# A change to a kernel

A Trainium2 kernel in raw Bass. Each change is traced through the code before it is run; then its result is given, and at the end why.

## The inputs

From the reference program:

~~~python
kernel_name = 'mk_gps_d2_gnn_r16_cf0e25'
~~~

The reference program's inputs, by name, type and shape:

~~~text
x: float32 [3125, 256]
src: int32 [100000]
dst: int32 [100000]
edge_weight: float32 [100000]
L0_gnn_eps: float32 [1]
L0_gnn_W1: float32 [256, 512]
L0_gnn_b1: float32 [512]
L0_gnn_W2: float32 [512, 256]
L0_gnn_b2: float32 [256]
L0_gnn_gamma: float32 [256]
L0_gnn_beta: float32 [256]
L0_mix_t: float32 [4]
L0_mix_w_qkv: float32 [256, 384]
L0_mix_mem_kv: float32 [2, 4, 32, 4]
L0_mix_w_out: float32 [128, 256]
L0_mix_b_out: float32 [256]
L0_mix_g_out: float32 [256]
L0_mix_g_pre: float32 [256]
L0_ffn_Wg: float32 [8, 256]
L0_ffn_bg: float32 [8]
L0_ffn_W1: float32 [8, 1024, 256]
L0_ffn_b1: float32 [8, 1024]
L0_ffn_W2: float32 [8, 256, 1024]
L0_ffn_b2: float32 [8, 256]
L1_gnn_W1: float32 [256, 256]
L1_gnn_b1: float32 [256]
L1_gnn_W2: float32 [256, 256]
L1_gnn_b2: float32 [256]
L1_mix_w_qkv: float32 [1536, 256]
L1_mix_w_out: float32 [256, 512]
L1_mix_b_out: float32 [256]
L1_ffn_Wr: float32 [256, 8]
L1_ffn_W1s: float32 [256, 1024]
L1_ffn_b1s: float32 [1024]
L1_ffn_W2s: float32 [1024, 256]
L1_ffn_b2s: float32 [256]
L1_ffn_W1p: float32 [8, 256, 1024]
L1_ffn_b1p: float32 [8, 1024]
L1_ffn_W2p: float32 [8, 1024, 256]
L1_ffn_b2p: float32 [8, 256]
~~~

## The kernel

This version passes the check below. Parts that the changes do not touch are left out, as marked.

~~~python
from contextlib import ExitStack
import concourse.bass as bass
from concourse import mybir
F32 = mybir.dt.float32
I32 = mybir.dt.int32
BF16 = mybir.dt.bfloat16
F32R = mybir.dt.float32r
ALU = mybir.AluOpType
ACT = mybir.ActivationFunctionType
AX = mybir.AxisListType.X
AXY = mybir.AxisListType.XY
N = 3125
D = 256
T = 25
G = 7
NP = T * 128
# ... lines 17 to 28 left out
NSLOT = 32
# ... lines 30 to 57 left out
def program(nc, ctx, a, out):
    at, sems = {}, {}
    def S(name):
        if name not in sems:
            sems[name] = ctx.enter_context(nc.semaphore(name))
        return sems[name]
# ... lines 64 to 78 left out
    XT = sb("XT", [128, 2, NP])
# ... lines 80 to 126 left out
    B = [b[:, :] for b in bankt]
# ... lines 128 to 150 left out
    def keys(t, o):
        return t[:, o:o + WINDOWS].bitcast(BF16).rearrange("p (w two) -> p w two", two=2)
    lo2, key2 = keys(DR, 1600), keys(DR, 0)
# ... lines 154 to 318 left out
    def keys_act(e):
        for f in range(FILLS):
            e.wait_ge(S("keyT"), f + 1)
            e.copy(lo2[:, windows_of(f), :], twice(fill_of(f))).then_inc(S("lo16"), 1)
# ... lines 323 to 335 left out
    def highs_act(e, f):
        e.wait_ge(S("keyT"), 2 * FILLS + f + 1)
        e.copy(parts2[f][:, :, 0, :], twice(part_of(f))).then_inc(S("lo16"), 1)
    def dve_step(f, k):
        return FILLS + 4 * (f // 2) + 2 * k + f % 2 + 1
    def act_step(f, k):
        return FILLS + 6 * (f // 2) + 2 * k + f % 2 + 1
    def rest_of(f):
        o = windows_of(f)
        return left[f][:, 0:o.stop - o.start]
    def first_rest_dve(e, f):
        e.wait_ge(S("lo16"), act_step(f, 0))
        e.tensor_tensor(rest_of(f), part_of(f), parts2[f][:, :, 0, 0], ALU.subtract).then_inc(S("key16"), 1)
    def mids_act(e, f):
        e.wait_ge(S("key16"), dve_step(f, 0))
        e.copy(parts2[f][:, :, 1, :], twice(rest_of(f))).then_inc(S("lo16"), 1)
    def second_rest_dve(e, f):
        e.wait_ge(S("lo16"), act_step(f, 1))
        e.tensor_tensor(rest_of(f), rest_of(f), parts2[f][:, :, 1, 0], ALU.subtract).then_inc(S("key16"), 1)
    def lows_act(e, f):
        e.wait_ge(S("key16"), dve_step(f, 1))
        e.copy(parts2[f][:, :, 2, :], twice(rest_of(f))).then_inc(S("lo16"), 1)
    st6 = small[:, 100:250].rearrange("p (t k) -> p t k", k=6)
    mv = small[:, 250:300].rearrange("p (t k) -> p t k", k=2)
    rstd = small[:, 300:325]
    nbias = small[:, 350:375]
    PAIRS = (T + 1) // 2
    def pair(p):
        return 2 * p, min(2, T - 2 * p)
    def add_pe(e, k, p, ready):
        t0, n = pair(p)
        ready(t0, n)
        if p >= 2:
            e.wait_ge(S("xadd"), PAIRS * (k // 2) + p - 1)
        for j in range(n):
            for c in range(2):
                t = e.transpose(B[4 + p % 2][:, j * D + c * 128:j * D + (c + 1) * 128],
                                (XT, H)[k // 2][:, c, (t0 + j) * 128:(t0 + j + 1) * 128], ident)
        t.then_inc(S("addT"), 1)
    def add_dve(e, k, p):
        t0, n = pair(p)
        e.wait_ge(S("addT"), PAIRS * (k // 2) + p + 1)
        e.tensor_tensor(X[:, t0:t0 + n, :], X[:, t0:t0 + n, :],
                        B[4 + p % 2][:, 0:n * D].rearrange("p (t d) -> p t d", d=D), ALU.add).then_inc(S("xadd"), 1)
        e.wait_ge(S("xadd"), PAIRS * (k // 2) + p + 1)
    def normed(k, g):
        return (2 * T + G) * k + 2 * (normed_tiles(k, g)[-1] + 1) + g + 1
    def statistics_dve(e, k, g, ready):
        ts = normed_tiles(k, g)
        n = normed(k, g) - 1 - 2 * len(ts)
        for t in ts:
            ready(t)
            e.bn_stats(st6[:, t, :], X[:, t, :]).then_inc(S("norm"), 1)
        for j, t in enumerate(ts):
            e.wait_ge(S("norm"), n + j + 1)
            e.bn_aggr(mv[:, t, :], st6[:, t, :]).then_inc(S("norm"), 1)
        e.wait_ge(S("norm"), n + 2 * len(ts))
    def norm_dve(e, k, ready, spare=None):
        for g in range(G):
            ts, i = normed_tiles(k, g), G * k + g + 1
            o = slice(ts[0], ts[-1] + 1)
            statistics_dve(e, k, g, ready)
            e.tensor_scalar(rstd[:, o], mv[:, o, 1], 1.0, 1e-5, ALU.mult, ALU.add).then_inc(S("var"), 1)
            e.wait_ge(S("std"), i)
            e.reciprocal(rstd[:, o], rstd[:, o]).then_inc(S("norm"), 1)
            e.wait_ge(S("norm"), normed(k, g))
            e.scalar_tensor_tensor(nbias[:, o], mv[:, o, 0], -1.0, rstd[:, o], ALU.mult, ALU.mult).then_inc(S("nb"), 1)
            if g:
                turn_dve(e, k, g - 1)
            if spare is not None:
                spare(g)
        turn_dve(e, k, G - 1)
    def norm_act(e, k, spare=None):
        for g in range(G):
            ts, i = normed_tiles(k, g), G * k + g + 1
            o = slice(ts[0], ts[-1] + 1)
            e.wait_ge(S("var"), i)
            e.sqrt(rstd[:, o], rstd[:, o]).then_inc(S("std"), 1)
            e.wait_ge(S("nb"), i)
            for t in ts:
                e.activation(XN[:, t, :], X[:, t, :], ACT.Identity, scale=rstd[:, t:t + 1],
                             bias=nbias[:, t:t + 1]).then_inc(S("xn"), 1)
            if g:
                turn_act(e, k, g - 1)
# ... lines 420 to 429 stand in the diff
                if c == 0:
                    e.wait_ge(S("xn"), T * k + t + 1)
                m = e.transpose(bk[:, j * 128:(j + 1) * 128], XN[:, t, c * 128:(c + 1) * 128], ident)
            m.then_inc(S("xT"), 1)
    BOTH = {1: (3, 4, 5, 6)}
# ... lines 435 to 450 stand in the diff
        for t in normed_tiles(k, g):
            for c in range(2):
                m = e.matmul(B[7][:, t * 8:t * 8 + 128].rearrange("p (r k) -> p r k", k=8), XT[:, c, t * 128:(t + 1) * 128],
                             wg[k // 2][:, c, :].unsqueeze(1).to_broadcast([128, 16, 8]),
                             start=(c == 0), stop=(c == 1), skip_group_check=True)
        if g == G - 1:
            m.then_inc(S("score"), 1)
    def warm_pe(e, bank, n):
        for _ in range(n):
            e.matmul(B[bank][:, 0:128], ident, tri, start=True, stop=True)
    def norm_pe(e, k, ready=None):
        for g in range(G):
            if ready is not None:
                for p in range(2 * g, min(2 * g + 2, PAIRS)):
                    add_pe(e, k, p, ready)
# ... lines 466 to 472 stand in the diff
        if ready is not None:
            scores_pe(e, k, G - 2)
            scores_pe(e, k, G - 1)
    def x_added(e, k):
        def ready(t):
            if t == 0 and k == 1:
                e.wait_ge(S("x_re"), 80)
            if t % 2 == 0:
                add_dve(e, k, t // 2)
        return ready
    def x_back(e):
        def ready(t):
            if t in BACK:
                e.wait_ge(S(f"sp{BACK.index(t)}"), 16)
        return ready
    class Group:
        def __init__(self, wide, base, space, n):
            self.wide, self.base, self.space, self.n = wide, base, space, n
        def rows_of_blocks(self, k):
            o = self.base + k * self.space
            return self.wide[:, o:o + (128 + k) * self.n].rearrange("p (t c) -> p t c", c=128 + k)
        def q(self):
            return self.rows_of_blocks(0)
        def k(self, n):
            return self.rows_of_blocks(1)[:, 0:n, 0:128]
        def one(self):
            return self.rows_of_blocks(2)[:, :, 128:129]
        def tile(self, i, k):
            o = self.base + k * self.space + (128 + k) * i
            return self.wide[:, o:o + 128 + (k == 2)]
        def qkv(self, i):
            o, s = self.base + 128 * i, self.space + i
            return self.wide[:, o:o + 3 * s].rearrange("p (k c) -> p k c", c=s)[:, :, 0:128]
    wide_r1 = nc.alloc_sbuf_tensor_at("wide_r1", [128, 4096], F32, offset=at["R1"])
    sections = [Group(wide_wb, 0, 2838, 22), Group(wide_r1, 2048, 388, 3)]
    QT = [sections[t // 22].tile(t % 22, 0) for t in range(T)]
    KT = [sections[t // 22].tile(t % 22, 1) for t in range(T)]
    VT = [sections[t // 22].tile(t % 22, 2) for t in range(T)]
    groups = [(sections[0].q()[:, 0:11, :], sections[0].k(22)[:, 0:11, :], 0, 11),
              (sections[0].q()[:, 11:22, :], sections[0].k(22)[:, 11:22, :], 11, 11),
              (sections[1].q(), sections[1].k(3), 22, 3)]
    sd = small[:, 300:350].rearrange("p (k t) -> p k t", k=2)
    rs = small[:, 832:857]
    grow = small[:, 325:350]
    qm, qd = small[:, 375:475], small[:, 475:575]
    km, kb, kmore = small[:, 575:703], small[:, 704:832], small[:, 100:228]
    k2 = small[:, 904:906]
    s2, r2 = small[:, 906:931], small[:, 931:956]
    cwo = yob[1][:, 0, :]
    qt = [SC[:, i, :] for i in range(2)]
    junk = [yob[0][:, 0, :], yob[0][:, 1, :], yob[1][:, 1, :], SC[:, 2, 0:D]]
    LENGTHS = {2: slice(0, 12), 4: slice(12, 20), 6: slice(20, T)}
    M0P_KMAX, M0P_KALL, M0P_CTX, M0P_MASKED, M0P_CWO = range(5)
    M0A_PLACES, M0A_KEXP, M0A_MEM = WG - COUNTED, WG - COUNTED + 1, WG - COUNTED + 5
    M0V_W, M0V_RS, M0V_GROW, M0V_REL, M0V_KMAX, M0V_DIAG, M0V_KSUB, M0V_MEM, M0V_MASKED, M0V_CTX, M0V_CWO = (
        0, 2, 5, 6, 7, 8, 9, 13, 14, 15, 16)
    HEAD_SCALE = 32 ** -0.5
    def rows_of(t):
        return 128 if t < T - 1 else LAST
    def full_of(t0, n):
        return n if t0 + n < T else n - 1
    def qk_bank(t):
        return B[4 + t % 4]
    def out_bank(t):
        return B[2 + 2 * (t // 4 % 2) + t % 4 // 2]
    def out_of(t):
        return out_bank(t)[:, t % 2 * D:(t % 2 + 1) * D]
    def tiles_evacuated(g):
        return range(4 * (g - 2), T if g == G - 1 else 4 * (g - 1)) if g >= 2 else range(0)
    def first_norm_dve(e, c):
        for g in range(G):
            ts, i = tiles_of(g), g + 1
            o = slice(ts[0], ts[-1] + 1)
            if g == 0:
                e.wait_ge(S("x_in0"), 16)
                e.wait_ge(S("set"), 4)
            if g == 3:
                e.wait_ge(S("x_in1"), 32)
            statistics_dve(e, 0, g, lambda t: None)
            c.add(e.tensor_scalar(sd[:, 1, o], mv[:, o, 1], 1.0, None, ALU.mult))
# ... lines 553 to 615 left out
    def first_products_pe(e, g):
        if g == 0:
            e.wait_ge(S("mix0_dve"), M0V_W + 2)
        e.wait_ge(S("xt0"), g + 1)
        e.wait_ge(S("xt1"), g + 1)
        for t in tiles_of(g):
            if t >= 4:
                e.wait_ge(S("qkv"), t - 3)
            e.matmul(qk_bank(t)[:, 0:384], XT[:, 0, t * 128:(t + 1) * 128], gw[:, 0, :], start=True, stop=False)
            e.matmul(qk_bank(t)[:, 0:384], XT[:, 1, t * 128:(t + 1) * 128], gw[:, 1, :], start=False, stop=True).then_inc(S("qk"), 1)
    def mix0_pe(e):
# ... lines 627 to 630 left out
        warm_pe(e, 2, 24)
# ... lines 632 to 644 left out
        for j in range(G + 1):
            if j < G:
# ... lines 647 to 651 left out
                for k, t in enumerate(tiles_of(j)):
# ... lines 653 to 661 left out
    def outs_pe(e, j):
# ... lines 663 to 665 left out
        for k, t in enumerate(tiles_of(j)):
# ... lines 667 to 677 left out
    def mix0_act(e):
# ... lines 679 to 684 left out
        for i, (_, k, t0, n) in enumerate(groups):
# ... lines 686 to 694 left out
        for j in range(G + 1):
            if j < G:
# ... lines 697 to 700 left out
                e.copy(qt[j % 2][:, 0:n], B[j % 2][:, 0:n]).then_inc(S("qt"), 1)
# ... lines 702 to 852 left out
    def hots_pe(e, n):
# ... lines 854 to 856 left out
        for w in octets(n):
            bk = B[w % 4]
# ... lines 859 to 864 left out
            for q in range(4):
# ... lines 866 to 868 left out
                e.matmul(bk[:, o:o + 2 * KEYS], lo, key[:, 0:2 * KEYS], start=(q == 0), stop=False, skip_group_check=True)
                for p in (2, 3):
                    m = e.matmul(bk[:, o + KEYS:o + 2 * KEYS], lo, key[:, p * KEYS:(p + 1) * KEYS],
                                 start=False, stop=(q == 3 and p == 3), skip_group_check=True)
            m.then_inc(S("win"), 1)
    def hots_act(e, n):
        for w in octets(n):
# ... lines 876 to 885 left out
            for i, (to, name) in enumerate(((CNT, "cev"), (AWB, "wev"))):
                e.copy(to[b % 2][:, :, 8 * j:8 * j + 8].rearrange("p h (q r) -> p q h r", r=2), bank[:, :, i]).then_inc(S(name), 1)
# ... lines 888 to 906 left out
    def sums_pe(e, b, i):
        bk = B[4 + b % 2]
# ... lines 909 to 915 left out
        for h in range(T * i // 8, T * (i + 1) // 8):
            for x in (xnh, xnl):
                m = e.matmul(bk[:, 0:D], CNT[b % 2][:, h, :], x[:, h * D:(h + 1) * D],
# ... lines 919 to 921 left out
    def sums_act(e, b):
# ... lines 923 to 925 left out
        e.copy(sums[b % 2], B[4 + b % 2][:, 0:D]).then_inc(S("sev"), 1)
# ... lines 927 to 931 left out
    def sums_dve(e, b):
        n = columns_of(b)
        to = XT[:, :, 128 * b:128 * b + n]
# ... lines 935 to 943 left out
    def layer1_pe(e, q, hc):
# ... lines 945 to 953 left out
        for c in range(2):
            m = e.matmul(B[6 + hc // 2][:, hc % 2 * 256:hc % 2 * 256 + w], w1[:, c, hc * 128:(hc + 1) * 128], XT[:, c, o],
# ... lines 956 to 973 left out
    def layer2_act(e, q):
# ... lines 975 to 977 left out
        for c in range(2):
            e.activation(XT[:, c, o], B[6][:, c * 256:c * 256 + w], ACT.Identity, bias=b2c[:, c:c + 1]).then_inc(S("lay"), 1)
    def stats_dve(e, q):
        o = pair_cols(q)
        e.wait_ge(S("lay"), 6 * q + 6)
        for c in range(2):
            e.bn_stats(bst[:, c, q, :], XT[:, c, o.start:min(N, o.stop)]).then_inc(S("bst"), 1)
# ... lines 985 to 989 left out
    def layers_pe(e, b, i):
        for part, (later, at) in enumerate(PARTS_AT):
# ... lines 992 to 1004 left out
    def count_act(e):
        highs_act(e, 2)
        for b in range(T + 6):
            for i in range(8):
                if has_batch(b, i):
                    hots_act(e, 8 * b + i)
                if b == 0 and 1 <= i < 6:
                    if i == 1:
                        e.wait_ge(S("fold"), 2 * WG)
                    e.copy(xnh[:, fifth(i - 1)], xn_all[:, fifth(i - 1)]).then_inc(S("xnh"), 1)
# ... lines 1015 to 1028 left out
    def count_dve(e, d):
# ... lines 1030 to 1061 left out
        for j in range(SHARED_BANDS):
            h = XT[:, 1, fives(j)]
# ... lines 1064 to 1067 left out
    def count_pool(e):
# ... lines 1069 to 1073 left out
        with e.Else():
# ... lines 1075 to 1079 left out
            e.tensor_scalar(XT[:, :, :], XT[:, :, :], epsc, None, ALU.mult).then_inc(S("xts"), 1)
            e.wait_ge(S("xts"), 3)
            with e.Fori(0, EDGES) as i:
                s, d = ends(e, i)
                for c in range(2):
                    e.dma_start(XT[:, c, bass.ds(d, 1)], XD[bass.ds(s, 1), c * 128:(c + 1) * 128].rearrange("o p -> p o"),
# ... lines 1086 to 1128 left out
    def band_act(e, j):
        for c in range(1 if j < SHARED_BANDS else 2):
            h = XT[:, c, fives(j)]
# ... lines 1132 to 1197 left out
    def route_act(e, L):
# ... lines 1199 to 1216 left out
        e.copy(r.probT, B[7][0:2 * T + 1, 384:512]).then_inc(S("probs"), 1)
# ... lines 1218 to 1425 left out
    wbr2, xtr, drr = rounded("WB", 2 * PC, P1 + P2), rounded("XT", 2 * PC), rounded("DR", PC)
    r1r, war, scr = rounded("R1", 2 * PC), rounded("wa", PC), rounded("SC", 4 * TS)
    xt_all = XT[:, :, :].rearrange("p c n -> p (c n)")
# ... lines 1429 to 1469 left out
    def load_sp(e, L, half, u, i):
# ... lines 1471 to 1474 left out
        for k, (f, t) in enumerate(span[half]):
# ... lines 1476 to 1511 left out
    def parts_act(e, L, half, u, pieces=(0, 1)):
# ... lines 1513 to 1515 left out
        for k in pieces:
            e.wait_ge(S(f"raw{half}{k}"), 16 * (u + 1))
            if k == 0 and last is not None:
# ... lines 1519 to 1521 left out
                else:
                    e.wait_ge(S("yd"), last + 1)
            e.copy(h[:, k * HID:(k + 1) * HID], wraw[half][k][:, 0:HID]).then_inc(name, 1)
        if 1 not in pieces:
            return
        e.copy(b, wraw[half][1][:, HID:]).then_inc(name, 1)
# ... lines 1528 to 1539 left out
    def scale_act(e, L, i):
# ... lines 1541 to 1543 left out
        e.wait_ge(S("yd"), f + 1)
# ... lines 1545 to 1583 left out
    def turned_act(e, L, i):
# ... lines 1585 to 1588 left out
        e.copy(xh_, B[4]).then_inc(S("xs"), 1)
# ... lines 1590 to 1603 left out
    def second_dve(e, L, i):
# ... lines 1605 to 1610 left out
        e.tensor_tensor(yob[s % 2][:, :, :], B[5 + f % 2].rearrange("p (s d) -> p s d", s=2),
                        b2.unsqueeze(1).to_broadcast([128, 2, D]), ALU.add).then_inc(S("yd"), 1)
# ... lines 1613 to 1639 left out
    def out_dve(e, L, i):
        if_used(e, L, i, lambda: second_dve(e, L, i), lambda: owed(e, "yd", tile_of(L, i), 1))
    def first_pe(e, L, f, u, w):
# ... lines 1643 to 1645 left out
        for hp in range(4):
            if f:
                e.wait_ge(S("act1"), 4 * (f - 1) + hp + 1)
            for q in range(2):
                hc = 2 * hp + q
                for c in range(2):
                    for n, (p, x) in enumerate(((wh, xh_), (wh, xl_), (wl, xh_))):
# ... lines 1653 to 1655 left out
    def second_pe(e, L, f, u, w):
# ... lines 1657 to 1660 left out
        if f >= 2:
            e.wait_ge(S("yd"), f - 1)
        bk = B[5 + f % 2]
        for s in range(w // 128):
            for hc in range(8):
                for n, (x, p) in enumerate(((hh, wh), (hh, wl), (hl, wh))):
                    m = e.matmul(bk[:, s * D:(s + 1) * D], x[:, hc * w + s * 128:hc * w + (s + 1) * 128],
# ... lines 1668 to 1680 left out
    def slots_pe(e, L):
        turned_pe(e, L, 0)
        for i in range(NSLOT):
# ... lines 1684 to 1695 left out
            if i == 0 and L == 0:
                warm_pe(e, 5, 10)
# ... lines 1698 to 1766 left out
    def shared_x(i):
        return XT[:, :, i * TS:i * TS + shared_w(i)]
    def shared_dve(e, i):
# ... lines 1770 to 1778 left out
        e.tensor_tensor(xv, xv, b2.unsqueeze(1).to_broadcast([128, n, D]), ALU.add).then_inc(S("yd"), 1)
    def shared_sp(e, i):
        n = shared_w(i) // 128
        e.wait_ge(S("yd"), NSLOT + i + 1)
# ... lines 1783 to 1813 left out
    xth, xtl = (v.rearrange("p (c n) -> p c n", c=2) for v in (hr_[:, :], XNr[:, :]))
    kvh, kvl = (piece(wbr2, i).rearrange("p (c n) -> p c n", c=2) for i in range(2))
# ... lines 1816 to 1828 left out
    def key_bank(t):
        return B[t % 4]
    def value_bank(t):
        return B[4 + t % 3]
    def cols_of(g):
        return slice(g * 512, min((g + 1) * 512, NP))
    def key_weights_act(e):
        e.wait_ge(S("centred"), 2)
        for c in range(2):
            e.copy(kvh[:, c], wkv[:, c]).then_inc(S("high1"), 1)
    def key_weights_dve(e):
        for i in range(2):
            e.wait_ge(S("high1"), 0 + i + 1)
            e.tensor_tensor(kvl[:, i], wkv[:, i], kvh[:, i].bitcast(F32), ALU.subtract).then_inc(S("low1"), 1)
    def split_act(e, g):
        e.wait_ge(S("xt0"), 2 * G + g + 1)
        e.wait_ge(S("xt1"), 2 * G + g + 1)
        for c in range(2):
            e.copy(xth[:, c, cols_of(g)], XT[:, c, cols_of(g)]).then_inc(S("high1"), 1)
    def split_dve(e, g):
        for k in range(2):
            e.wait_ge(S("high1"), 2 + 2 * g + k + 1)
            e.tensor_tensor(xtl[:, k, cols_of(g)], XT[:, k, cols_of(g)], xth[:, k, cols_of(g)].bitcast(F32),
                            ALU.subtract).then_inc(S("low1"), 1)
    def mix1_act(e):
        for t in range(T + 2):
            if t >= 2:
                _, g8 = norms_of(t - 2)
                e.wait_ge(S("kvnorm"), t - 1)
                e.sqrt(g8, g8).then_inc(S("kvroot"), 1)
            if t >= T:
                continue
            sq = sqbuf[t % 2]
            if t >= 2:
                e.wait_ge(S("kvsum"), t - 1)
            for c2, bk in enumerate((key_bank(t), value_bank(t))):
                e.wait_ge(S("kvm"), 2 * t + c2 + 1)
                e.activation(sq[:, c2 * 512:(c2 + 1) * 512], bk, ACT.Square).then_inc(S("kvsq"), 1)
            if t >= 4:
                e.wait_ge(S("dots"), t - 3)
            e.copy(kvbuf[t % 4][:, 512:1024], value_bank(t)).then_inc(S("vals"), 1)
            if t % 4 == 0 and t + 4 < T:
                split_act(e, t // 4 + 1)
    def mix1_dve(e, c):
        for t in range(T + 2):
            if t >= 2:
                _, g8 = norms_of(t - 2)
                e.wait_ge(S("kvroot"), t - 1)
                c.add(e.reciprocal(g8, g8))
                if t >= 6:
                    e.wait_ge(S("dots"), t - 5)
                c.wait()
                e.tensor_tensor(kvbuf[(t - 2) % 4][:, 0:512].rearrange("p (g d) -> p g d", d=64),
                                key_bank(t - 2).rearrange("p (g d) -> p g d", d=64),
                                g8.unsqueeze(2).to_broadcast([128, 8, 64]), ALU.mult).then_inc(S("keys"), 1)
            if t >= T:
                continue
            v16, g8 = norms_of(t)
            if t >= 4:
                e.wait_ge(S("keys"), t - 3)
            e.wait_ge(S("kvsq"), 2 * t + 2)
            e.tensor_reduce(v16, sqbuf[t % 2].rearrange("p (g d) -> p g d", d=64), AX, ALU.add).then_inc(S("kvsum"), 1)
            e.wait_ge(S("kvsum"), t + 1)
            c.add(e.tensor_scalar(v16, v16, 1.0 / 64, 1e-5, ALU.mult, ALU.add))
            c.wait()
            e.tensor_tensor(g8, v16[:, 0:8], v16[:, 8:16], ALU.mult).then_inc(S("kvnorm"), 1)
            if t % 4 == 0 and t + 4 < T:
                split_dve(e, t // 4 + 1)
        for t in range(3):
            project_low(e, 0, t)
        e.wait_ge(S("dots"), T)
        e.scalar_tensor_tensor(bd, dt4, 1.0 / N, mask64.unsqueeze(1).to_broadcast([128, 4, 128]),
                               ALU.mult, ALU.mult).then_inc(S("mixed_dve"), 1)
        for t in range(3, 5):
            project_low(e, 0, t)
        for i in range(2):
            e.wait_ge(S("mixed_pe"), MIXP_RJ + i + 1)
            e.tensor_copy(rj[:, 2 * i:2 * i + 2, :], B[RJ_BANKS[i]].rearrange("p (j n) -> p j n", j=2)).then_inc(S("mixed_dve"), 1)
        for t in range(5, 8):
            project_low(e, 0, t)
        e.wait_ge(S("mixed_pe"), MIXP_MW + 1)
        e.tensor_copy(mw, B[MW_BANK].rearrange("p (c n) -> p c n", c=2)).then_inc(S("mixed_dve"), 1)
        biases_dve(e, c)
        for t in range(8, T):
            project_low(e, 0, t)
        for t in range(T):
            e.wait_ge(S("mixed_pe"), MIXP_OUT + t + 1)
            e.tensor_tensor(X[:, t, :], X[:, t, :], out_bank1(t)[:, 0:D], ALU.add).then_inc(S("mixed_dve"), 1)
            e.wait_ge(S("mixed_dve"), MIXV_OUT + 2 * (t + 1) - 1)
# ... lines 1918 to 1928 stand in the diff
                for j in range(4):
                    m = e.matmul(dt4[:, j, :], kb_[0:r, 512 + j * 128:512 + (j + 1) * 128], kb_[0:r, j * 128:(j + 1) * 128],
                                 start=(t == 3 and j == 0), stop=(t == T + 2), skip_group_check=True)
                m.then_inc(S("dots"), 1)
# ... lines 1933 to 1950 stand in the diff
        e.wait_ge(S("w_o"), 32)
        for j in range(4):
            m = e.matmul(B[RJ_BANKS[j // 2]][:, j % 2 * D:(j % 2 + 1) * D], bd[:, j, :], wo1[:, j, :],
                         start=(j % 2 == 0), stop=(j % 2 == 1), skip_group_check=True)
            if j % 2:
                m.then_inc(S("mixed_pe"), 1)
        for t in range(5, 8):
            project_tile_pe(e, 0, t)
        e.wait_ge(S("mixed_dve"), MIXV_RJ + 2)
        for c in range(2):
            for j in range(4):
                m = e.matmul(B[MW_BANK][:, c * D:(c + 1) * D], wq[:, j, c * 128:(c + 1) * 128], rj[:, j, :],
                             start=(c == 0 and j == 0), stop=(j == 3), skip_group_check=True)
        m.then_inc(S("mixed_pe"), 1)
        for t in range(8, T):
            project_tile_pe(e, 0, t)
        e.wait_ge(S("mixed_dve"), MIXV_MW + 1)
        for t in range(T):
            if t >= 3:
                e.wait_ge(S("mixed_dve"), MIXV_OUT + 2 * (t - 2) - 1)
            bk = out_bank1(t)
            e.matmul(bk[:, 0:D], XT[:, 0, t * 128:(t + 1) * 128], mw[:, 0, :], start=True, stop=False)
            e.matmul(bk[:, 0:D], XT[:, 1, t * 128:(t + 1) * 128], mw[:, 1, :], start=False, stop=True).then_inc(S("mixed_pe"), 1)
    b9 = small[:, 964:968].rearrange("p (k c) -> p k c", k=2)
    wbr = rounded("wb_", D)
    lows = ([war[:, i * D:(i + 1) * D] for i in range(4)] + [r1r[:, i * D:(i + 1) * D] for i in range(16)]
            + [war[:, i * D:(i + 1) * D] for i in range(4, 8)] + [wbr[:, :]])
    highs = [XNr[:, t * D:(t + 1) * D] for t in range(T)]
    cs = [SC[:, i, 0:PW] for i in range(2)]
    NW = PB * T
    def conv_source(k):
        return (XT, H)[k]
    def convolved_to(n):
        return 2 * min((n + PW - 1) // PW, PB)
    def last_in(p):
        return max(g for g in range(PB) if g % 4 == p)
    def project_tile_pe(e, k, t):
        src, bk = conv_source(k), project_bank(k, t)
        if k:
            if t >= 6:
                e.wait_ge(S("lows"), T * k + t - 5)
            else:
                e.wait_ge(S("cfree"), 2 * last_in(t // 2) + 2)
            e.wait_ge(S("conv"), convolved_to((t + 1) * 128))
        elif t >= 5:
            e.wait_ge(S("lows"), t - 4)
        elif t < 3:
            e.wait_ge(S("vals"), T - 2 + t)
        for c in range(2):
            m = e.matmul(bk[:, 0:D], src[:, c, t * 128:(t + 1) * 128], gc[k][:, c, :], start=(c == 0), stop=(c == 1))
        m.then_inc(S("proj"), 1)
    def project_act(e, k):
        e.wait_ge(S("dinv"), 1)
        for t in range(T):
            e.wait_ge(S("proj"), T * k + t + 1)
            e.activation(highs[t], project_bank(k, t)[:, 0:D], ACT.Copy, scale=dcol[:, t:t + 1]).then_inc(S("highs"), 1)
    def project_low(e, k, t):
        if t == 0:
            e.wait_ge(S("dinv"), 1)
        e.wait_ge(S("highs"), T * k + t + 1)
        e.scalar_tensor_tensor(lows[t], project_bank(k, t)[:, 0:D], dcol[:, t:t + 1], highs[t].bitcast(F32),
                               ALU.mult, ALU.subtract).then_inc(S("lows"), 1)
    def split_w(m):
        return SPLIT[m % PR][:, 0:PW], SPLIT[m % PR][:, PW:2 * PW]
    def weights_landed(m):
        return 16 * (m // PR + 1)
    def conv_sp(e, k):
        if k == 0:
            wait_aw(e)
            e.wait_ge(S("fill"), 16 * NF)
            e.wait_ge(S("settled"), 1)
        for n in range(NW):
            m = NW * k + n
            band, st = divmod(n, T)
            if m >= PR:
                e.wait_ge(S("wlow"), m - PR + 1)
            e.dma_start(RAW[m % PR], AW[st * 128:(st + 1) * 128, band * PW:(band + 1) * PW]).then_inc(S(f"ab{m % PR}"), 16)
            if k and band and st == T - 1:
                last_rows_sp(e, band - 1)
    def own_columns(n):
# ... lines 2031 to 2047 left out
    def weight_high(e, m):
# ... lines 2049 to 2053 left out
        e.copy(split_w(m)[0], RAW[m % PR]).then_inc(S("whigh"), 1)
# ... lines 2055 to 2096 left out
    def conv_pe(e, k):
        for band in range(PB):
# ... lines 2099 to 2104 left out
            for st in range(T):
# ... lines 2106 to 2110 left out
                for c in range(2):
                    o = slice(c * 128, (c + 1) * 128)
                    for i, (x, y) in enumerate(((highs, ah), (highs, al), (lows, ah))):
# ... lines 2114 to 2139 left out
    def last_add_pe(e, g):
        ts = normed_tiles(3, g)
        e.wait_ge(S("conv"), 2 * PB + 2 * (g + 1))
        if g:
            e.wait_ge(S("xadd"), PAIRS + g)
            e.wait_ge(S("xt1"), G * 3 + g)
        for j, t in enumerate(ts):
# ... lines 2147 to 2150 left out
    def last_turn_pe(e, g):
        ts = normed_tiles(3, g)
        e.wait_ge(S("xn"), T * 3 + ts[-1] + 1)
        e.wait_ge(S("xadd"), PAIRS + g + 1)
        if g:
            e.wait_ge(S("xt0"), G * 3 + g)
        for c in range(2):
            for j, t in enumerate(ts):
                m = e.transpose(B[turn_banks(g)[c]][:, j * 128:(j + 1) * 128], staged(t)[:, c * 128:(c + 1) * 128], ident)
            m.then_inc(S("xT"), 1)
    def last_scores_pe(e, g):
        e.wait_ge(S("xt0"), G * 3 + g + 1)
        e.wait_ge(S("xt1"), G * 3 + g + 1)
        for t in normed_tiles(3, g):
            for c in range(2):
                m = e.matmul(B[7][:, t * 8:t * 8 + 8], XT[:, c, t * 128:(t + 1) * 128], wg[1][:, c, :],
# ... lines 2167 to 2192 left out
    def last_moments_dve(e, g):
        ts = normed_tiles(3, g)
        n = last_done(g) + 1
        o = slice(ts[0], ts[-1] + 1)
        for j, t in enumerate(ts):
# ... lines 2198 to 2202 left out
        ts = normed_tiles(3, g)
# ... lines 2204 to 2208 left out
    def last_turn_dve(e, g):
        ts = normed_tiles(3, g)
        e.wait_ge(S("xT"), 2 * (G * 3 + g) + 2)
        e.tensor_copy(XT[:, 1, ts[0] * 128:(ts[-1] + 1) * 128], B[turn_banks(g)[1]][:, 0:len(ts) * 128]).then_inc(S("xt1"), 1)
# ... lines 2213 to 2222 left out
            last_turn_dve(e, g)
    def last_root_act(e, g):
        ts = normed_tiles(3, g)
        o = slice(ts[0], ts[-1] + 1)
        e.wait_ge(S("var"), G * 3 + g + 1)
        e.sqrt(rstd[:, o], rstd[:, o]).then_inc(S("std"), 1)
    def last_rows_act(e, g, j):
        t = BANDS[g] + j
        if j == 0:
            e.wait_ge(S("nb"), G * 3 + g + 1)
            if g >= 2:
                e.wait_ge(S("xT"), 2 * (G * 3 + g - 1))
                e.wait_ge(S("xd_out"), 160 + 16 * (g - 1))
        e.activation(staged(t), X[:, t, :], ACT.Identity, scale=rstd[:, t:t + 1],
                     bias=nbias[:, t:t + 1]).then_inc(S("xn"), 1)
    def last_turn_act(e, g):
        ts = normed_tiles(3, g)
        e.wait_ge(S("xT"), 2 * (G * 3 + g) + 1)
        e.copy(XT[:, 0, ts[0] * 128:(ts[-1] + 1) * 128], B[turn_banks(g)[0]][:, 0:len(ts) * 128]).then_inc(S("xt0"), 1)
    def last_norm_act(e, g, st):
        if st == 13:
            last_root_act(e, g)
        if 15 <= st < 15 + len(normed_tiles(3, g)):
            last_rows_act(e, g, st - 15)
        if st == 20:
            last_turn_act(e, g)
    def last_rows_sp(e, g):
        ts = normed_tiles(3, g)
        e.wait_ge(S("xn"), T * 3 + ts[-1] + 1)
        e.dma_start(XD[ts[0] * 128:(ts[-1] + 1) * 128, :].rearrange("(t p) d -> p t d", p=128),
                    staged_group(g)).then_inc(S("xd_out"), 16)
    def x_ready(e, k):
        def ready(t):
            e.wait_ge(S("xadd"), PAIRS * (k // 2) + t // 2 + 1)
        return ready
    def xn_ready(e, k):
        def ready(t):
            e.wait_ge(S("xn"), T * k + t + 1)
        return ready
    def sp_program(e):
        early_sp(e)
        e.wait_ge(S("qk"), T)
        store_sp(e, XD, XN, "xd_out", xn_ready(e, 0))
        zero_sp(e)
        late_sp(e)
        for g in range(5):
            e.wait_ge(S("xmix"), (5 * g + 4) // 2 + 1)
            e.dma_start(Y[g * 640:(g + 1) * 640, :].rearrange("(t p) d -> p t d", p=128),
                        X[:, 5 * g:5 * g + 5, :]).then_inc(S(f"x_out{g // 3}"), 16)
        weights_out_sp(e)
        reload_sp(e)
        weights_sp(e)
        store_sp(e, Y, X, "y_out", x_ready(e, 1))
        store_sp(e, XD, XN, "xd_out", xn_ready(e, 1))
        begin_sp(e, 0)
        slots_sp(e, 0)
        fetch_sp(e)
        roots_sp(e)
        e.wait_ge(S("dots"), T)
        conv_sp(e, 0)
        conv_sp(e, 1)
        e.wait_ge(S("wmm"), 2 * NW)
        load_sp(e, 1, 0, SHARED, None)
        load_sp(e, 1, 1, SHARED, None)
        last_rows_sp(e, G - 1)
        between(e, iter(()), lambda i: None, lambda: begin_sp(e, 1), lambda i: shared_sp(e, i))
        slots_sp(e, 1)
        wait_out(e)
        wait_all_added(e, 1)
    def act_program(e):
        loads_act(e)
        windows_act(e)
        first_norm_act(e)
        mix0_act(e)
        count_act(e)
        bn_act(e)
        norm_act(e, 1, lambda g: later_bands_act(e, g))
        finish(route_act(e, 0))
        parts_act(e, 0, 0, 0)
        e.wait_ge(S("slots"), 1)
# ... lines 2303 to 2309 stand in the diff
        project_act(e, 1)
        conv_act(e, 1)
        parts_act(e, 1, 0, SHARED)
        def begin():
            e.wait_ge(S("slots"), 3)
            parts_act(e, 1, 0, use_of(1, 0))
        def tile(i):
            first_act(e, 1, NSLOT + i, SHARED, shared_w(i))
            if i == 0:
                last_root_act(e, G - 1)
                parts_act(e, 1, 1, SHARED)
                for j in range(4):
                    last_rows_act(e, G - 1, j)
            if i == 1:
                last_turn_act(e, G - 1)
        between(e, route_act(e, 1), tile, begin, lambda i: None)
        slots_act(e, 1)
    def pool_program(e):
        windows_pool(e)
        degrees_pool(e)
        count_pool(e)
        e.wait_ge(S("xd_out"), 160)
        e.wait_ge(S("fill"), 16 * NF)
        gather_pool(e, 0, 0)
        slots_pool(e, 0, lambda: e.wait_ge(S("y_out"), 80))
        own_edges_pool(e, 0)
        own_edges_pool(e, 1)
        between(e, iter(()), lambda i: None, lambda: gather_pool(e, 1, 0), lambda i: None)
        slots_pool(e, 1, lambda: wait_out(e))
    def dve_program(e):
        c = Chain(e, S("chain"))
        sets_dve(e, c)
        windows_dve(e, c)
        first_norm_dve(e, c)
        mix0_dve(e, c)
        count_dve(e, c)
        norm_dve(e, 1, x_added(e, 1))
        finish(route_dve(e, 0, c))
        parts_dve(e, 0, 0, 0)
# ... lines 2349 to 2355 stand in the diff
            project_low(e, 1, t)
        conv_dve(e, 1, c)
        parts_dve(e, 1, 0, SHARED)
        halves_dve(e, shared_x(0), NSLOT, TS)
        last_add_dve(e, G - 1)
        for j in range(4):
            last_statistics_dve(e, G - 1, j)
        last_moments_dve(e, G - 1)
        steps = route_dve(e, 1, c)
        def tile(i):
            first_dve(e, 1, NSLOT + i, shared_w(i))
            if i == 0:
                last_scales_dve(e, G - 1)
                parts_dve(e, 1, 1, SHARED)
            if i == 1:
                last_turn_dve(e, G - 1)
            if i + 1 < SHT:
                halves_dve(e, shared_x(i + 1), NSLOT + i + 1, shared_w(i + 1))
        between(e, steps, tile, lambda: parts_dve(e, 1, 0, use_of(1, 0)), lambda i: shared_dve(e, i))
        slots_dve(e, 1, c)
    def pe_program(e):
        first_norm_pe(e)
        mix0_pe(e)
        count_pe(e)
        e.wait_ge(S("wev"), OCTETS)
        warm_pe(e, 0, 18)
        norm_pe(e, 1, h_scaled(e))
        warm_pe(e, 6, 26)
        finish(route_pe(e, 0))
        warm_pe(e, 6, 50)
        slots_pe(e, 0)
        warm_pe(e, 7, 50)
        norm_pe(e, 2)
        mix1_pe(e)
        conv_pe(e, 0)
        for t in range(T):
            project_tile_pe(e, 1, t)
        conv_pe(e, 1)
        warm_pe(e, 4, 14)
        last_add_pe(e, G - 1)
        warm_pe(e, 6, 14)
        def tile(i):
            first_pe(e, 1, NSLOT + i, SHARED, shared_w(i))
            if i == 0:
                warm_pe(e, 6, 8)
            if i == 1:
                last_turn_pe(e, G - 1)
        def second(i):
            second_pe(e, 1, NSLOT + i, SHARED, shared_w(i))
            if i == 0:
                last_scores_pe(e, G - 1)
        between(e, route_pe(e, 1), tile, lambda: None, second)
        slots_pe(e, 1)
    block = ctx.enter_context(nc.Block())
    @block.sync
    def _(e):
        sp_program(e)
    @block.scalar
    def _(e):
        act_program(e)
    @block.gpsimd
    def _(e):
        pool_program(e)
    @block.vector
    def _(e):
        dve_program(e)
    @block.tensor
    def _(e):
        pe_program(e)
def _layout(i):
    import numpy as np
    f = {k: np.asarray(v) for k, v in i.items()}
    def flat(v, pad):
        return np.concatenate([v, np.asarray(pad, v.dtype)])
    def pcol(v):
        return v.reshape(-1, 128).T
    def pack(w1, b1, w2, b2):
        n = w1.shape[0]
        return np.concatenate([
            w1.reshape(n, 2, 128, HID).transpose(0, 2, 1, 3).reshape(n, 128, 2 * HID),
            b1.reshape(n, 8, 128).transpose(0, 2, 1),
            w2.reshape(n, 8, 128, D).transpose(0, 2, 1, 3).reshape(n, 128, 8 * D),
            np.broadcast_to(b2[:, None, :], (n, 128, D))], axis=2)
    k = np.arange(128)
    window = np.arange(WG)[None, :] * 128 + k[:, None]
    dst = flat(f["dst"], NP + np.arange(EP - EDGES))
    src = flat(f["src"], np.full(EP - EDGES, NP - 1))
    ew = flat(f["edge_weight"], np.zeros(EP - EDGES))
    consts = np.concatenate([
        np.eye(128), k[:, None] < k[None, :], k[:, None] // 32 == k[None, :] // 32, k[:, None] // 64 == k[None, :] // 64,
        np.broadcast_to(np.arange(8), (128, 8)), (k < LAST)[:, None],
        np.broadcast_to(np.arange(NSLOT) * TS, (128, NSLOT)), np.where(window < WINDOWS, 2 * window, -10000) - 0.5,
        np.broadcast_to(k, (128, 128)),
        np.where(np.arange(T) * 128 + k[:, None] < N, np.arange(T) * 128 + k[:, None] + 1, 0), NP + 128 + k[:, None], NP + 256 + k[:, None]], axis=1).astype(np.float32)
    mem = f["L0_mix_mem_kv"].reshape(2, 128, 4)
    return {
        "x": f["x"], "src": src, "dst": dst, "ew": ew, "edges": np.stack([dst, src, ew.view(np.int32)], axis=1).reshape(-1),
        "first": dst[0:784 * 128:128],
        "consts": consts,
        "g_w1": f["L0_gnn_W1"], "g_w2": f["L0_gnn_W2"], "eps": f["L0_gnn_eps"],
        "m_wqkv": f["L0_mix_w_qkv"], "m_wout": f["L0_mix_w_out"], "m_bout": f["L0_mix_b_out"], "m_gout": f["L0_mix_g_out"],
        "m_mk": mem[0], "m_mkT": mem[0].T, "m_mvT": mem[1].T,
        "f0_wg": f["L0_ffn_Wg"].reshape(8, 2, 128).transpose(2, 1, 0).reshape(128, 16), "f0_bg": f["L0_ffn_bg"],
        "f1_wg": f["L1_ffn_Wr"].reshape(2, 128, 8).transpose(1, 0, 2).reshape(128, 16),
        "c_w1": f["L1_gnn_W1"], "c_w2": f["L1_gnn_W2"],
        "l_wq": f["L1_mix_w_qkv"][0:512], "l_wkv": f["L1_mix_w_qkv"][512:].T, "l_wout": f["L1_mix_w_out"].T,
        "l_bout": f["L1_mix_b_out"],
        "cols": np.concatenate([pcol(f["L0_gnn_b1"]), pcol(f["L0_gnn_b2"]), pcol(f["L0_gnn_gamma"]), pcol(f["L0_gnn_beta"]),
                                pcol(f["L0_mix_g_pre"]), pcol(f["L1_gnn_b1"]), pcol(f["L1_gnn_b2"])], axis=1),
        "f0_pack": pack(f["L0_ffn_W1"].transpose(0, 2, 1), f["L0_ffn_b1"], f["L0_ffn_W2"].transpose(0, 2, 1), f["L0_ffn_b2"]),
        "f1_pack": pack(np.concatenate([f["L1_ffn_W1p"], f["L1_ffn_W1s"][None]]),
                        np.concatenate([f["L1_ffn_b1p"], f["L1_ffn_b1s"][None]]),
                        np.concatenate([f["L1_ffn_W2p"], f["L1_ffn_W2s"][None]]),
                        np.concatenate([f["L1_ffn_b2p"], f["L1_ffn_b2s"][None]])),
    }
# ... lines 2471 to 2485 left out
~~~

## The check

Each version is built for the chip and then run in the instruction-level simulator with its race detector on. The run must end, and the outputs must be finite and agree with the reference within bounds. A version can fail by a data race, a semaphore race, a deadlock, NaN or inf, wrong values, a read of memory that it has not written, or a refusal by the build. The simulator fills memory that was never written with NaN and refuses most reads of bytes that still belong to an earlier tile.

## Change 1, to the kernel above

~~~diff
--- before.py
+++ after.py
@@ -420,10 +420,12 @@
             if spare is not None:
                 spare(g)
         turn_act(e, k, G - 1)
+    def turn_bank(k, g, c):
+        return B[(2, 3, 6, 7)[2 * (g % 2) + c]] if k == 2 else B[(2 * g + c) % 4]
     def turn_pe(e, k, g):
         ts = normed_tiles(k, g)
         for c in range(2):
-            bk = B[(2 * g + c) % 4]
+            bk = turn_bank(k, g, c)
             if g >= 2:
                 e.wait_ge(S(f"xt{c}"), G * k + g - 1)
             for j, t in enumerate(ts):
@@ -435,16 +437,16 @@
     def turn_act(e, k, g):
         ts = normed_tiles(k, g)
         e.wait_ge(S("xT"), 2 * (G * k + g) + 1)
-        e.copy(XT[:, 0, ts[0] * 128:(ts[-1] + 1) * 128], B[2 * g % 4][:, 0:len(ts) * 128]).then_inc(S("xt0"), 1)
+        e.copy(XT[:, 0, ts[0] * 128:(ts[-1] + 1) * 128], turn_bank(k, g, 0)[:, 0:len(ts) * 128]).then_inc(S("xt0"), 1)
         if g in BOTH.get(k, ()):
             e.wait_ge(S("xT"), 2 * (G * k + g) + 2)
-            e.copy(XT[:, 1, ts[0] * 128:(ts[-1] + 1) * 128], B[(2 * g + 1) % 4][:, 0:len(ts) * 128]).then_inc(S("xt1"), 1)
+            e.copy(XT[:, 1, ts[0] * 128:(ts[-1] + 1) * 128], turn_bank(k, g, 1)[:, 0:len(ts) * 128]).then_inc(S("xt1"), 1)
     def turn_dve(e, k, g):
         if g in BOTH.get(k, ()):
             return
         ts = normed_tiles(k, g)
         e.wait_ge(S("xT"), 2 * (G * k + g) + 2)
-        e.tensor_copy(XT[:, 1, ts[0] * 128:(ts[-1] + 1) * 128], B[(2 * g + 1) % 4][:, 0:len(ts) * 128]).then_inc(S("xt1"), 1)
+        e.tensor_copy(XT[:, 1, ts[0] * 128:(ts[-1] + 1) * 128], turn_bank(k, g, 1)[:, 0:len(ts) * 128]).then_inc(S("xt1"), 1)
     def scores_pe(e, k, g):
         e.wait_ge(S("xt0"), G * k + g + 1)
         e.wait_ge(S("xt1"), G * k + g + 1)
@@ -466,7 +468,10 @@
             if g:
                 turn_pe(e, k, g - 1)
             if ready is None:
-                warm_pe(e, 7, 6)
+                if g < 5:
+                    warm_pe(e, 5, 6)
+                else:
+                    keys_values_pe(e, g - 5)
             if ready is not None and g >= 2:
                 scores_pe(e, k, g - 2)
         turn_pe(e, k, G - 1)
@@ -1918,11 +1923,26 @@
             e.tensor_tensor(X[:, t, :], X[:, t, :], bout1, ALU.add).then_inc(S("mixed_dve"), 1)
             if t % 4 == 3 and t // 4 < PR - 1:
                 weight_low(e, t // 4)
+    EARLY = 2
+    def keys_values_pe(e, t):
+        if t == 0:
+            e.wait_ge(S("low1"), 2)
+        if t % 4 == 0:
+            e.wait_ge(S("low1"), 2 + 2 * (t // 4) + 2)
+        for c2, bk in enumerate((key_bank(t), value_bank(t))):
+            if c2 == 0 and t >= 4:
+                e.wait_ge(S("keys"), t - 3)
+            if c2 == 1 and t >= 3:
+                e.wait_ge(S("vals"), t - 2)
+            for c in range(2):
+                for n, (x, w) in enumerate(((xth, kvh), (xth, kvl), (xtl, kvh))):
+                    m = e.matmul(bk, x[:, c, t * 128:(t + 1) * 128], w[:, c, c2 * 512:(c2 + 1) * 512],
+                                 start=(c == 0 and n == 0), stop=(c == 1 and n == 2))
+            m.then_inc(S("kvm"), 1)
     def mix1_pe(e):
         e.wait_ge(S("xt0"), 3 * G)
         e.wait_ge(S("xt1"), 3 * G)
-        e.wait_ge(S("low1"), 0 + 2)
-        for t in range(T + 3):
+        for t in range(EARLY, T + 3):
             if t >= 3:
                 r, kb_ = rows_of(t - 3), kvbuf[(t - 3) % 4]
                 e.wait_ge(S("keys"), t - 2)
@@ -1933,18 +1953,7 @@
             if t >= T:
                 project_tile_pe(e, 0, t - T)
                 continue
-            if t % 4 == 0:
-                e.wait_ge(S("low1"), 2 + 2 * (t // 4) + 2)
-            for c2, bk in enumerate((key_bank(t), value_bank(t))):
-                if c2 == 0 and t >= 4:
-                    e.wait_ge(S("keys"), t - 3)
-                if c2 == 1 and t >= 3:
-                    e.wait_ge(S("vals"), t - 2)
-                for c in range(2):
-                    for n, (x, w) in enumerate(((xth, kvh), (xth, kvl), (xtl, kvh))):
-                        m = e.matmul(bk, x[:, c, t * 128:(t + 1) * 128], w[:, c, c2 * 512:(c2 + 1) * 512],
-                                     start=(c == 0 and n == 0), stop=(c == 1 and n == 2))
-                m.then_inc(S("kvm"), 1)
+            keys_values_pe(e, t)
         for t in range(3, 5):
             project_tile_pe(e, 0, t)
         e.wait_ge(S("mixed_dve"), MIXV_BD + 1)
@@ -2303,7 +2312,7 @@
         e.wait_ge(S("xd_out"), 160)
         slots_act(e, 0)
         key_weights_act(e)
-        norm_act(e, 2, lambda g: split_act(e, 0) if g == G - 1 else None)
+        norm_act(e, 2, lambda g: split_act(e, 0) if g == 4 else None)
         mix1_act(e)
         project_act(e, 0)
         conv_act(e, 0)
@@ -2349,7 +2358,7 @@
         centre_dve(e, c)
         slots_dve(e, 0, c)
         key_weights_dve(e)
-        norm_dve(e, 2, x_back(e), lambda g: split_dve(e, 0) if g == G - 1 else None)
+        norm_dve(e, 2, x_back(e), lambda g: split_dve(e, 0) if g == 4 else None)
         mix1_dve(e, c)
         conv_dve(e, 0, c)
         for t in range(T):
~~~

### Trace

1. Hunks in order.
- `turn_bank` is new. For k=2 it gives banks 2,3 on even g and 6,7 on odd g; otherwise (2g+c)%4 as before. `turn_pe`, `turn_act` and `turn_dve` all use it.
- `norm_pe` with `ready is None`: six warm matmuls move from bank 7 to bank 5 for g<5. At g=5,6 `keys_values_pe(0)` and `(1)` run instead.
- `keys_values_pe` is split out of `mix1_pe`, whose loop now starts at `EARLY = 2`. It touches `low1`, `keys`, `vals`, `kvm`, banks t%4 and 4+t%3.
- `split_act(0)` and `split_dve(0)` move from spare g=6 to spare g=4. They touch `xth` (`hr_`), `xtl` (`XNr`), `high1`, `low1`.

2. Turn banks. For k=2, g=0 gives 2,3; g=1 gives 6,7; g=2 gives 2,3 again; g=6 gives 2,3. The reuse wait is `S(f"xt{c}"), G * k + g - 1`. At g=2 it is 15, which is the evacuation of g=0 in the same banks. At g=6 it is 19, the evacuation of g=4. `BOTH` holds only k=1, so `xt0` comes from ACT and `xt1` from DVE. For k=1 the formula is unchanged. Closed by that wait.

3. Can moving the split deadlock? PE at g=5 issues `turn_pe(4)`, then waits `low1` at 2 and at 2+0+2=4. The first two increments come from `key_weights_dve`, the next two from `split_dve(0)`.
DVE reaches spare(4) after statistics, `var`, `nb` of g=4 and `turn_dve(2, 3)`. That turn waits `xT` at 2*17+2=36, which `turn_pe(3)` supplies at PE g=4. ACT reaches its own spare(4) after `xn` of group 4 and `turn_act(2, 3)`, which needs `xT` 35. `split_act(0)` waits `xt0` and `xt1` at 15, met by group 0. DVE then waits `high1` at 3 and 4. Nothing in this chain needs PE g=5, so it closes.

4. Does the earlier `xtl` write clobber `XN` rows still to be transposed? `xtl` is `XNr` viewed as (c n) with n=3200. Columns 0:512 of c=0 are words 0:512, tiles 0 and 1 of `XN`. For c=1 they are words 3200:3712, tiles 12 to 14. With four tiles per group, as `cols_of` and `split_act` imply, tile 14 lies in group 3. `turn_dve(3)` has waited for `xT` 36, after both transposes of group 3. Groups 4 to 6 use tiles 16 to 24. No overlap remains, and g=4 is the first safe place.

5. `xth` through `hr_`. ACT overwrites it after `xt0`>=15, which follows PE's group 0 transposes, issued after `slots_pe`. The Trainium skill's TensorE page says matmuls complete in program order, so earlier PE readers of that buffer are finished. `xt1`>=15 likewise puts DVE past `slots_dve`. The allocation of `hr_` is left out, but the printed users close.

6. Operands of the early products. `kvh` is written by ACT before `high1` 2, `kvl` by DVE after it, and `xth`, `xtl` before `low1` 4. PE's wait for 4 covers all of them. Tiles 0 and 1 need columns 0:256, within `cols_of(0)`.

7. Banks of the early products. t=0 uses 0 and 4; t=1 uses 1 and 5. Turns use 2,3,6,7, so there is no overlap. By g=5 PE has waited for `xn` of group 4, which follows DVE's `var` of that group and hence all DVE and ACT slot work. Then t=2 uses 2 and 6, after `mix1_pe` waits `xt0` and `xt1` at 21, so groups 5 and 6 are evacuated. t=3 uses key bank 3 and value bank 4 under `vals`>=1. `kvm` still reaches two per tile in order: 4 after the early pair, then `mix1_pe` from t=2. The dots start at t=3, still within the loop. Closed.

8. The warm matmuls on bank 5. For g=1 to 4 they follow `turn_pe(g-1)`, whose `xn` wait puts DVE past its slot work. At g=0 there is no turn before them: `if g:` is false and `ready` is None. The sequence is `slots_pe(e, 0)`, `warm_pe(e, 7, 50)`, then `warm_pe(e, 5, 6)`. `warm_pe` contains no wait.
Who last used bank 5? `second_pe` writes `bk = B[5 + f % 2]`, and `second_dve` reads `B[5 + f % 2]` into `yob`, then increments `yd`. So even tiles of layer 0 lie in bank 5.

9. Does PE learn that the last bank 5 read ended? The printed PE wait is `e.wait_ge(S("yd"), f - 1)` for f>=2. At f=2 it is 1, tile 0 read. At f=16 it is 15, tile 14 read. If f=31 is the last, it is 30: tiles 0 to 29 are read, and tile 30, in bank 5, needs 31. If the last tile used is an even one, its own read comes after its `second_pe` and no printed PE wait follows it.
With f=31 last, order could also come through the DVE halves that `second_pe(31)` consumes, if DVE makes them after `second_dve(30)`. That order is in `slots_dve`, which is left out, as is the body of `slots_pe`. The line `if i == 0 and L == 0: warm_pe(e, 5, 10)` fills a gap on the first trip only, which fits a loop where later trips put the previous tile's second layer there. In such a loop the halves of tile 31 precede the read of tile 30.

10. Was this access harmless before? The old warm matmuls at g=0 went to bank 7, which the printed slot code does not use. The first turn into a slot bank waited for `xn`, so no wait on the last `yd` was needed at the end of `slots_pe`. The change is the first to need one and adds none. The fifty matmuls on bank 7 delay PE but give no semaphore order. The Trainium skill's PSUM page says that a TensorE write and a VectorE read on one bank × quadrant collide and are not arbitrated by the hardware, so a semaphore is required by bank.

11. Weighing. The split move, the turn banks, the early products and the counts all close. The open fault is the g=0 warm write to bank 5 against DVE's last `second_dve` read of that bank, ordered by no printed line. It is met before anything else in the changed code. Left-out lines in `slots_pe` or `slots_dve` could still order it, so a pass stays possible. The forecast is a data race on bank 5.

Verdict before the run: it fails with a data race (chance of passing: 42 in 100).

### Result

The version failed with a data race.

~~~text
PsumBankConflict: PSUM bank conflict (core 0): PE WRITE(bank5) and the earlier DVE READ(bank5) both use PSUM bank 5, partitions 0-31, and nothing orders them: the earlier instruction is DVE instruction #1531 and engine PE is only synchronized with DVE instructions through #1527.
Prior Instruction I-15941 : DVE TensorTensor wait:S[late0]>=64 out=[dt.float32@yo0_set:[[512, 128], [1, 512]]] in=[dt.float32@bank5_set:[[512, 128], [1, 512]], dt.float32@rows_set:[[776, 128], [0, 2], [1, 256]]] op=AluOpType.add  update:S[yd]++1
Current Instruction I-31294 :  PE Matmult out=[dt.float32@bank5_set:[[512, 128], [1, 128]]] in=[dt.float32@CB_set+128:[[721, 128], [1, 128]], dt.float32@CB_set:[[721, 128], [1, 128]]] start_tensor_calc=True stop_tensor_calc=True tile_size=(128, 128) tile_position=(0, 0) 
~~~

## Trying a fix

Steps 8 and 9 found this fault. PE WRITE(bank5) is the g=0 matmul of `warm_pe(e, 5, 6)`. DVE READ(bank5) is instruction #1531, the `yd` add in `second_dve`; PE is synchronized with DVE only through #1527. The write must leave bank 5 until `turn_pe` has waited for `xn`.

~~~diff
--- before.py
+++ after.py
@@ -470,5 +470,5 @@
             if ready is None:
                 if g < 5:
-                    warm_pe(e, 5, 6)
+                    warm_pe(e, 5 if g else 7, 6)
                 else:
                     keys_values_pe(e, g - 5)
~~~

At g=0 the six matmuls return to bank 7, right behind the fifty already there, as in the passing kernel. From g=1 `turn_pe(g - 1)` has waited for `xn`, which follows `nb` and all earlier DVE slot reads. Bank 7 is next written by PE itself in `turn_pe(2, 1)`, in queue order, before any evacuation. No count or wait changes. The risk left is a second fault in the early products, through a left-out allocation or bank user. Chance of passing: 87 in 100.

The patched version passed the check.

The run bears out the forecast: with the g = 0 matmuls on bank 7 the race is gone and no second fault shows. It was not run on a chip. The patch cures the fault and gives up only the move to bank 5 on the first trip. "The write must leave bank 5" is too strong: a PE wait for DVE's last slot read, ahead of `norm_pe(e, 2)`, would also order the pair.

## Why change 1 failed

The rule is the one of the skill's PSUM page: two engines on one bank × quadrant need a semaphore between them, and the bare order of PE's own queue gives none. Before the change bank 5 was first written after `slots_pe(e, 0)` in `mix1_pe`, behind waits on `xt0` and `xt1`. On a chip a collision raises an error and the read mostly returns wrong data, if the two meet in time; whether the 50 bank 7 matmuls would outlast the read is not run.

The trace in hindsight. The forecast was right, and steps 8 and 9 decided it. Step 6 is false in a detail: "`kvl` by DVE after it" (after `high1` 2). Half 0 waits only `high1` >= 1; half 1 waits 2. The `low1` wait for 4 still covers both. Step 9 left the order through `slots_dve` open and guessed the loop shape of `slots_pe`; the result settles that nothing orders the reported pair. Step 10's claim about bank 7 holds for the printed slot code, as it says; that no slot code uses it, and step 4's four tiles per group, rest on left-out lines. The patched version passes, which agrees with steps 2 to 7 closing the remaining hunks in the simulator, though no run tested those hunks one by one.

To carry over. When filler matmuls move to another PSUM bank, find the last read or write of the new bank by another engine and check that PE's semaphore waits, direct or through a third engine, put PE after it; check too that the next access by another engine waits for PE. Look especially on the first loop trip where a guarded block and its wait are skipped.
